# A change to a kernel

A Trainium2 kernel in raw Bass. Each change is traced through the code before it is run; then its result is given, and at the end why.

## The inputs

From the reference program:

~~~python
kernel_name = 'mk_conv_preact_d1_conv_nchw128_846b3b'
_drawn_inputs = setup_inputs
def setup_inputs(seed: int = 0):
    np.random.seed(seed)
    _w = jnp.asarray
    def _rec_inputs():
        import jax
        import jax.numpy as jnp
        _gk = jax.random.key(seed)
        x = -0.0001142 + 0.9999 * jax.random.normal(jax.random.fold_in(_gk, 1), (64, 128, 36, 100), jnp.float32)
        return x
    x = _rec_inputs()
    def _L0_conv_setup():
        import jax, jax.numpy as jnp
        import numpy as np
        B, C, H, W = (64, 128, 36, 100)
        KSZ = 9
        PAD = 4
        key = jax.random.key(seed)
        k1, k2 = jax.random.split(key, 2)
        x = jax.random.normal(k1, (B, C, H, W), dtype=jnp.float32)
        kernel = jax.random.normal(k2, (C, KSZ, 1, C), dtype=jnp.float32) * 0.02
        bias = jnp.zeros((C,), dtype=jnp.float32)
        return {'x': x, 'kernel': kernel, 'bias': bias}
    _L0_conv_all = _L0_conv_setup()
    _L0_conv_in = {k: v for k, v in _L0_conv_all.items() if k in ('kernel', 'bias', )}
    del _L0_conv_all
    return {
        "x": x,
        "L0_conv_kernel": _L0_conv_in["kernel"],
        "L0_conv_bias": _L0_conv_in["bias"],
    }
def setup_inputs(seed=0):
    import zlib
    import numpy as np
    out = dict(_drawn_inputs(seed))
    spreads = {'L0_conv_bias': (0.0, 0.1)}
    factors = {}
    for name, (base, spread) in spreads.items():
        noise = np.random.default_rng([zlib.crc32(name.encode()), seed]).standard_normal(out[name].shape)
        drawn = base * np.exp(spread * noise) if base else spread * noise
        out[name] = jnp.asarray(drawn.astype(out[name].dtype))
    for name, factor in factors.items():
        out[name] = (out[name] * factor).astype(out[name].dtype)
    return out
~~~

## The kernel

This version passes the check below. Parts that the changes do not touch are left out, as marked.

~~~python
import concourse.bass as bass
from concourse import mybir
from contextlib import ExitStack
def conv_scan_kernel(nc: bass.Bass, x: bass.AP, taps: bass.AP, bias: bass.AP, out: bass.AP):
    f32 = mybir.dt.float32
    f32r = mybir.dt.float32r
    ALU = mybir.AluOpType
    ACT = mybir.ActivationFunctionType
    IMAGES, C, H, W = x.shape
    TAPS = taps.shape[1]
    PAD = TAPS // 2
    NORM_GROUP = 4
    EPS = 1e-5
    G = 5
    GROUPS = -(-IMAGES // G)
    HALF = H // 2
    CHUNK = HALF // 2
    STATS_ROWS = (2, 2 + G)
    COLS = G * W
    U = W // 2
    PAIRS = TAPS // 2
    Q = W + 2 * PAD
    V = Q // 2
    STORED_ROWS = ((0, 6), (6, 9))
    YOUNG_SLOTS, OLD_SLOTS = 3, 5
    BN = CHUNK * W // 2
    OLD_AT = 2 * 2 * 6
    EVEN_W, ODD_W, SUM_W, LAST_W = 0, PAIRS, 2 * PAIRS, 3 * PAIRS
    WEIGHTS = 3 * PAIRS + 1
    CHAINS = ("young", "old")
    x_view = x.rearrange("b c h w -> c b (h w)")
    out_view = out.rearrange("b c h w -> c b (h w)")
    ALL = slice(0, G)
    MISSING = G * GROUPS - IMAGES
    FIRST = slice(MISSING, G)
    def first_image(g, images):
        return g * G - MISSING + images.start
    def columns(images, width):
        return slice(images.start * width, images.stop * width)
    ctx = ExitStack()
    with ctx:
        def sb(name, shape, dt=f32):
            return ctx.enter_context(nc.sbuf_tensor(name, shape, dt))
        def sem(name):
            return ctx.enter_context(nc.semaphore(name))
        def pair_of(make, name):
            return {c: make(f"{name}_{c}") for c in CHAINS}
        x_young = sb("x_young", [C, YOUNG_SLOTS, G, CHUNK * W])
        x_old = sb("x_old", [C, OLD_SLOTS, G, CHUNK * W])
        x_ring = {"young": (x_young, YOUNG_SLOTS), "old": (x_old, OLD_SLOTS)}
        w_high = sb("w_high", [C, WEIGHTS, C], f32r)
        w_low = sb("w_low", [C, WEIGHTS, C], f32r)
        bias_col = sb("bias_col", [C, 1])
        y = pair_of(lambda n: sb(n, [C, COLS]), "y")
        shared = pair_of(lambda n: sb(n, [C, G * U]), "shared")
        x_norm = pair_of(lambda n: sb(n, [C, COLS]), "x_norm")
        qd_row = sb("qd_row", [C, 2, G, Q])
        q_row, d_row = qd_row[:, 0, :, :], qd_row[:, 1, :, :]
        high = pair_of(lambda n: sb(n, [C, 2, 2, G, V], f32r), "high")
        low = pair_of(lambda n: sb(n, [C, 2, 2, G, V], f32r), "low")
        group_mean = sb("group_mean", [C, C])
        bn = sb("bn", [C, G, OLD_AT + 2 * 3])
# ... lines 63 to 67 left out
        stat = sb("stat", [C, 6, G])
        norm = pair_of(lambda n: sb(n, [C, 2, G]), "norm")
        norm_next = sb("norm_next", [C, 2, G])
        y_ps = pair_of(lambda n: ctx.enter_context(nc.psum_tensor(n, [C, 2, 512], f32)), "y_ps")
        sum_ps = pair_of(lambda n: ctx.enter_context(nc.psum_tensor(n, [C, 512], f32)), "sum_ps")
        stat_ps = ctx.enter_context(nc.psum_tensor("stat_ps", [C, 512], f32))
        mean_ps, variance_ps = stat_ps[:, 0:G], stat_ps[:, G:2 * G]
        unread_ps = ctx.enter_context(nc.psum_tensor("unread_ps", [C, 512], f32))
        spare = x_young[:, YOUNG_SLOTS - 1, :, :].rearrange("p g n -> p (g n)")
        w_raw = spare[:, 0:TAPS * C].rearrange("p (k o) -> p k o", k=TAPS)
        w_sum = spare[:, TAPS * C:(TAPS + PAIRS) * C].rearrange("p (k o) -> p k o", k=PAIRS)
        weights_loaded = sem("weights_loaded")
        first_loaded = pair_of(lambda n: [[sem(f"{n}{k}_{b}") for b in range(G)] for k in range(2)],
                               "first_loaded")
        chunk_loaded = pair_of(sem, "chunk_loaded")
        chunk_stored = pair_of(sem, "chunk_stored")
        mask_cleared = sem("mask_cleared")
        mask_ready = sem("mask_ready")
        pads_cleared = sem("pads_cleared")
        sums_made = sem("sums_made")
        high_made = sem("high_made")
        weights_ready = sem("weights_ready")
        sum_done = pair_of(sem, "sum_done")
        y_done = pair_of(sem, "y_done")
        shared_ready = pair_of(sem, "shared_ready")
        norm_ready = pair_of(sem, "norm_ready")
        y_ready = pair_of(sem, "y_ready")
        q_ready = pair_of(sem, "q_ready")
        d_ready = pair_of(sem, "d_ready")
        input_step = pair_of(sem, "input_step")
        high_ready = pair_of(sem, "high_ready")
        low_ready = pair_of(sem, "low_ready")
        row_final = pair_of(sem, "row_final")
        bn_taken = sem("bn_taken")
        base_taken = sem("base_taken")
        sum_taken = sem("sum_taken")
        stats_step = sem("stats_step")
        scales_handed = sem("scales_handed")
        mean_in = sem("mean_in")
        mean_out = sem("mean_out")
        var_in = sem("var_in")
        var_out = sem("var_out")
        var_eps = sem("var_eps")
        root_ready = sem("root_ready")
        block = ctx.enter_context(nc.Block())
        def chunk_of(chain, phase):
            ring, slots = x_ring[chain]
            return (phase if chain == "young" else phase - 2) % slots
        def x_row(chain, slot, r, images=ALL):
            ring, _ = x_ring[chain]
            return ring[:, bass.ds(slot, 1), images, bass.ds(r * W, W)].rearrange("p s g w -> p (s g) w")
        def by_image(a, images=ALL):
            return a[:, columns(images, W)].rearrange("p (g w) -> p g w", w=W)
        S0, V0, VN = PAD - 2, (PAD - 2) // 2, U + 1
        def by_parity(part, images):
            return qd_row[:, part, images, S0:S0 + 2 * VN].rearrange("p g (v two) -> p two g v", two=2)
        def operand(a, part, images):
            return a[:, :, part, images, V0:V0 + VN]
        Q_PART, D_PART = -1, 0
        ODD, EVEN = -1, 0
        STEPS = ("odd_high", "odd", "odd_low", "even", "even_high", "d_odd_high", "d_even_high",
                 "d_odd", "d_even", "d_odd_low", "even_low", "d_even_low")
        BEFORE_ALONE = {"young": 0, "old": HALF * (GROUPS - 1)}
        BEFORE_PAIRED = {"young": HALF, "old": 0}
        def at_step(c, n, step):
            return len(STEPS) * (n - 1 - BEFORE_ALONE[c]) + STEPS.index(step) + 1
        def paired(c, n):
            return n - BEFORE_PAIRED[c]
        STAT_STEPS = 11
        @block.sync
        def _(sp):
            def load(chain, images, phase, group, k, done):
                ring, slots = x_ring[chain]
                row = k * CHUNK + (HALF if chain == "old" else 0)
                sp.dma_start(
                    ring[:, bass.ds(phase % slots, 1), images, :].rearrange("p s g n -> p (s g) n"),
                    x_view[:, bass.ds(first_image(group, images), images.stop - images.start), row * W:(row + CHUNK) * W],
                ).then_inc(done, 16)
            def load_first(chain, k):
                for b in range(FIRST.start, FIRST.stop):
                    load(chain, slice(b, b + 1), k, 0, k, first_loaded[chain][k][b])
            load_first("old", 0)
            sp.dma_start(w_raw, taps.rearrange("c k one o -> c k (one o)")).then_inc(weights_loaded, 16)
            sp.dma_start(bias_col[:, :], bias.rearrange("(c one) -> c one", one=1)).then_inc(weights_loaded, 16)
            load_first("old", 1)
            load_first("young", 0)
            load_first("young", 1)
            STORED = 16 * len(STORED_ROWS)
            def store(chain, images, phase, group, k, first, end):
                ring, _ = x_ring[chain]
                row = k * CHUNK + (HALF if chain == "old" else 0)
                sp.dma_start(
                    out_view[:, bass.ds(first_image(group, images), images.stop - images.start),
                             (row + first) * W:(row + end) * W],
                    ring[:, bass.ds(chunk_of(chain, phase), 1), images, first * W:end * W]
                    .rearrange("p s g n -> p (s g) n"),
                ).then_inc(chunk_stored[chain], 16)
            def period(i, young, old, ahead):
                for k in range(2):
                    p = 2 * i + k
                    if ahead:
                        if isinstance(i, int) and p == 0:
                            sp.wait_ge(weights_ready, 1)
                        else:
                            sp.wait_ge(chunk_stored["young"], STORED * p)
                        load("young", ALL, p + 2, i + 1, k, chunk_loaded["young"])
                        if not isinstance(i, int) or p > 2:
                            sp.wait_ge(chunk_stored["old"], STORED * (p - 2))
                        load("old", ALL, p + 2, i + 1, k, chunk_loaded["old"])
                    for first, end in STORED_ROWS:
                        if young:
                            sp.wait_ge(row_final["young"], 1 + HALF * i + CHUNK * k + end)
                            store("young", young, p, i, k, first, end)
                        if old:
                            sp.wait_ge(row_final["old"], 1 + HALF * (i - 1) + CHUNK * k + end)
                            store("old", old, p, i - 1, k, first, end)
            period(0, FIRST, None, True)
            period(1, ALL, FIRST, True)
            with sp.Fori(2, GROUPS - 1) as i:
                period(i, ALL, ALL, True)
            period(GROUPS - 1, ALL, ALL, False)
            period(GROUPS, None, ALL, False)
            sp.wait_ge(chunk_stored["young"], STORED * 2 * GROUPS)
            sp.wait_ge(chunk_stored["old"], STORED * 2 * GROUPS)
        @block.gpsimd
        def _(pool):
            nc.gpsimd.memset(group_mean[:, :], 1.0 / NORM_GROUP).then_inc(mask_cleared, 1)
            blocks = group_mean[:, :].rearrange("p (a b) -> p a b", b=NORM_GROUP)
            pool.wait_ge(mask_cleared, 1)
            nc.gpsimd.affine_select(out=blocks, in_=blocks, compare_op=ALU.is_ge, fill=0.0, base=0,
                                    pattern=[[-NORM_GROUP, C // NORM_GROUP], [0, NORM_GROUP]],
                                    channel_multiplier=1).then_inc(mask_cleared, 1)
            pool.wait_ge(mask_cleared, 2)
            nc.gpsimd.affine_select(out=blocks, in_=blocks, compare_op=ALU.is_ge, fill=0.0,
                                    base=NORM_GROUP - 1,
                                    pattern=[[NORM_GROUP, C // NORM_GROUP], [0, NORM_GROUP]],
                                    channel_multiplier=-1).then_inc(mask_ready, 1)
        WARM_PRODUCTS = 4
        @block.tensor
        def _(pe):
            def products(bank, weight, moving, start=False, stop=False):
                return nc.tensor.matmul(bank, weight, moving, start=start, stop=stop,
                                        skip_group_check=True)
            def row(c, images, n, alone, stats_of=None):
# ... lines 212 to 214 left out
                def shared_sum(w, moving, start=False, stop=False):
                    for j in range(PAIRS):
                        last = products(total, w[:, SUM_W + j, :], moving[:, 1, 0, images, j:j + U],
                                        start and j == 0, stop and j == PAIRS - 1)
                    return last
                def last_tap(parity, w, moving, start=False):
                    products(y_of[parity], w[:, LAST_W, :], moving[:, parity, 0, images, PAIRS:PAIRS + U],
                             start)
                def differences(parity, w, moving, stop=False):
                    at = ODD_W if parity else EVEN_W
                    for j in range(PAIRS):
                        last = products(y_of[parity], w[:, at + j, :], moving[:, parity, 1, images, j:j + U],
                                        stop=stop and j == PAIRS - 1)
                    return last
                if alone:
                    def wait_for(step):
                        pe.wait_ge(input_step[c], at_step(c, n, step))
                    wait_for("odd_high")
                    shared_sum(w_high, high[c], start=True)
                    shared_sum(w_low, high[c])
                    last_tap(1, w_high, high[c], start=True)
                    last_tap(1, w_low, high[c])
                    wait_for("odd_low")
                    shared_sum(w_high, low[c], stop=True).then_inc(sum_done[c], 1)
                    last_tap(1, w_high, low[c])
                    if stats_of is not None:
                        average_means(stats_of)
                    wait_for("even_high")
                    last_tap(0, w_high, high[c], start=True)
                    last_tap(0, w_low, high[c])
                    wait_for("d_odd_high")
                    differences(1, w_high, high[c])
                    differences(1, w_low, high[c])
                    if stats_of is not None:
                        average_variances(stats_of)
                    wait_for("d_even_high")
                    differences(0, w_high, high[c])
                    wait_for("d_odd_low")
                    differences(1, w_high, low[c], stop=True).then_inc(y_done[c], 1)
                    differences(0, w_low, high[c])
                    wait_for("even_low")
                    last_tap(0, w_high, low[c])
                    wait_for("d_even_low")
                    differences(0, w_high, low[c], stop=True).then_inc(y_done[c], 1)
                    return
                pe.wait_ge(high_ready[c], 2 * paired(c, n) + Q_PART)
                shared_sum(w_high, high[c], start=True)
                for parity in (1, 0):
                    last_tap(parity, w_high, high[c], start=True)
                if stats_of is not None:
                    average_means(stats_of)
                shared_sum(w_low, high[c])
                for parity in (1, 0):
                    last_tap(parity, w_low, high[c])
                pe.wait_ge(low_ready[c], 2 * paired(c, n) + Q_PART)
                shared_sum(w_high, low[c], stop=True).then_inc(sum_done[c], 1)
                if stats_of is not None:
                    average_variances(stats_of)
                for parity in (1, 0):
                    last_tap(parity, w_high, low[c])
                pe.wait_ge(high_ready[c], 2 * paired(c, n) + D_PART)
                for parity in (1, 0):
                    differences(parity, w_high, high[c])
                for parity in (1, 0):
                    differences(parity, w_low, high[c])
                pe.wait_ge(low_ready[c], 2 * paired(c, n) + D_PART)
                for parity in (1, 0):
                    differences(parity, w_high, low[c], stop=True).then_inc(y_done[c], 1)
            def average_means(g):
                pe.wait_ge(mean_in, g)
                nc.tensor.matmul(mean_ps, group_mean[:, :], mean_var[:, :, 0],
                                 start=True, stop=True).then_inc(mean_out, 1)
            def average_variances(g):
                pe.wait_ge(var_in, g)
                nc.tensor.matmul(variance_ps, group_mean[:, :], stat[:, 1, :],
                                 start=True, stop=True).then_inc(var_out, 1)
            def stay_warm():
                for _ in range(WARM_PRODUCTS):
                    products(unread_ps[:, 0:2 * C], w_high[:, 0, :], w_high[:, 0:2, :], start=True, stop=True)
            pe.wait_ge(mask_ready, 1)
            average_means(1)
            average_variances(1)
            pe.wait_ge(weights_ready, 1)
            def period(i, young, old, ahead):
                for k in range(2):
                    with pe.Fori(0, CHUNK - 1) as r:
                        plain(i, k, r, young, old)
                    if k == 1 and ahead:
                        row("young", young, HALF * i + HALF, not old, i + 2)
                        if old:
                            row("old", old, HALF * (i - 1) + HALF, False)
                        else:
                            stay_warm()
                    else:
                        plain(i, k, CHUNK - 1, young, old)
            def plain(i, k, r, young, old):
                if young:
                    row("young", young, HALF * i + CHUNK * k + r + 1, not old)
                if old:
                    row("old", old, HALF * (i - 1) + CHUNK * k + r + 1, not young)
                if not (young and old):
                    stay_warm()
            period(0, FIRST, None, True)
            period(1, ALL, FIRST, True)
            with pe.Fori(2, GROUPS - 1) as i:
                period(i, ALL, ALL, True)
            period(GROUPS - 1, ALL, ALL, False)
            period(GROUPS, None, ALL, False)
        @block.scalar
        def _(act):
            def normalise(c, images, slot, r, scales):
                row = x_row(c, slot, r)
                scales = norm_next if scales == "next" else norm[scales]
                for b in range(images.start, images.stop):
                    last = nc.scalar.activation(by_image(x_norm[c])[:, b, :], row[:, b, :], ACT.Identity,
                                                scale=scales[:, 0, b:b + 1],
                                                bias=scales[:, 1, b:b + 1])
                last.then_inc(norm_ready[c], 1)
            def high_parts(c, images, n, alone=False):
                if alone:
                    act.wait_ge(input_step[c], at_step(c, n, "even_high"))
                    return
                for part, ready in ((0, q_ready), (1, d_ready)):
                    act.wait_ge(ready[c], paired(c, n))
                    nc.scalar.activation(operand(high[c], part, images), by_parity(part, images),
                                         ACT.Copy).then_inc(high_ready[c], 1)
            def hand_scales(g):
                if not isinstance(g, int) or g > 1:
                    nc.scalar.activation(norm["old"][:, :, :], norm["young"][:, :, :],
                                         ACT.Copy).then_inc(scales_handed, 1)
                    act.wait_ge(scales_handed, 2 * g - 2)
                if isinstance(g, int) and g > GROUPS:
                    return
                nc.scalar.activation(norm["young"][:, :, :], norm_next[:, :, :],
                                     ACT.Copy).then_inc(scales_handed, 1)
                act.wait_ge(scales_handed, 2 * g - 1)
            def share(c, images, n):
                act.wait_ge(sum_done[c], n)
                out = columns(images, U)
                nc.scalar.activation(shared[c][:, out], sum_ps[c][:, out], ACT.Identity,
                                     bias=bias_col[:, 0:1]).then_inc(shared_ready[c], 1)
            def roots(g):
                act.wait_ge(var_eps, g)
                nc.scalar.activation(stat[:, 3, :], stat[:, 2, :], ACT.Sqrt).then_inc(root_ready, 1)
            def sum_of(chunk, k, b, square, n):
                act.wait_ge(sum_taken, n)
                nc.scalar.activation(unused[:, :], chunk, ACT.Square if square else ACT.Identity,
                                     bias=minus_base[:, k, bass.ds(b, 1)],
                                     accum_out=sums[:, int(square), k, bass.ds(b, 1)]).then_inc(sum_taken, 1)
            def base_of(chunk, k, b):
                nc.scalar.activation(minus_base[:, k, bass.ds(b, 1)], chunk[:, 0:1], ACT.Copy,
                                     scale=-1.0).then_inc(base_taken, 1)
            def image_chunk(slot, b):
                return x_old[:, bass.ds(slot, 1), bass.ds(b, 1), :].rearrange("p s b n -> p (s b n)")
            act.wait_ge(sum_taken, 1)
            nc.scalar.activation(unused[:, 0:1], unused[:, 0:1], ACT.Sqrt)
            for k in range(2):
                for b in range(FIRST.start, FIRST.stop):
                    n = k * (G - MISSING) + b - MISSING
                    act.wait_ge(first_loaded["old"][k][b], 16)
                    base_of(image_chunk(k, b), k, b)
                    act.wait_ge(base_taken, n + 1)
                    sum_of(image_chunk(k, b), k, b, False, 2 * n + 1)
                    sum_of(image_chunk(k, b), k, b, True, 2 * n + 2)
            roots(1)
            act.wait_ge(weights_loaded, 32)
            act.wait_ge(pads_cleared, 1)
            act.wait_ge(stats_step, STAT_STEPS)
            normalise("young", FIRST, 0, 0, "next")
            high_parts("young", FIRST, 1, True)
# ... lines 385 to 387 left out
            def period(i, young, old, ahead):
                for k in range(2):
                    p = 2 * i + k
                    ny, no = HALF * i + CHUNK * k + 1, HALF * (i - 1) + CHUNK * k + 1
                    def step(r, y_next, o_next, stats=False, last_stats=False):
                        b = r - STATS_ROWS[0]
                        n = (p + 2) * G + b - 2 * MISSING
                        chunk = image_chunk((p + 2) % OLD_SLOTS, b) if stats else None
                        if young:
                            high_parts("young", young, ny + r + 1, not old)
                            share(*(("old", old, no + r) if old else ("young", young, ny + r + 1)))
                            if y_next:
                                normalise("young", young, *y_next)
                        if stats:
                            act.wait_ge(chunk_loaded["old"], 16 * (p + 1))
                            base_of(chunk, k, b)
                            act.wait_ge(base_taken, n + 1)
                            sum_of(chunk, k, b, False, 2 * n + 1)
                        if last_stats:
                            roots(i + 2)
                        if old:
                            high_parts("old", old, no + r + 1, not young)
                            share(*(("young", young, ny + r + 1) if young else ("old", old, no + r + 1)))
                        if o_next:
                            normalise("old", old, *o_next)
                        if stats:
                            sum_of(chunk, k, b, True, 2 * n + 2)
                    def rows(slot_phase, r, on, c):
                        return (chunk_of(c, slot_phase), r, c) if on else None
                    for first, end in ((0, STATS_ROWS[0]), STATS_ROWS):
                        with act.Fori(first, end) as r:
                            step(r, rows(p, r + 2, young, "young"), rows(p, r + 2, old, "old"),
                                 ahead and first > 0)
                    if k == 0:
                        for r in (CHUNK - 2, CHUNK - 1):
                            step(r, rows(p + 1, r + 2 - CHUNK, young, "young"),
                                 rows(p + 1, r + 2 - CHUNK, old, "old"))
                        continue
                    r = CHUNK - 2
                    step(r, None, None, False, ahead)
                    r = CHUNK - 1
                    if young and ahead:
                        act.wait_ge(stats_step, STAT_STEPS * (i + 2))
                        normalise("young", ALL, chunk_of("young", p + 1), 0, "next")
                    if young and not ahead:
                        normalise("old", young, chunk_of("old", p + 1), 0, "young")
                    if young and old:
                        share("old", old, no + r)
                    if young:
# ... lines 437 to 453 left out
        def _(dve):
            def clear(a):
                return nc.vector.memset(a, 0.0)
# ... lines 457 to 471 left out
            nc.vector.tensor_copy(w_high[:, SUM_W:SUM_W + PAIRS, :], w_sum)
            nc.vector.tensor_copy(w_high[:, LAST_W, :], w_raw[:, TAPS - 1, :]).then_inc(high_made, 1)
            dve.wait_ge(high_made, 1)
            def low_weights(at, n, full):
                return nc.vector.tensor_tensor(w_low[:, at:at + n, :], full,
                                               w_high[:, at:at + n, :].bitcast(f32), ALU.subtract)
# ... lines 478 to 482 left out
            low_weights(LAST_W, 1, w_raw[:, TAPS - 1:TAPS, :]).then_inc(weights_ready, 1)
            def bn_half(slot, k, b, half):
                at = 6 * (2 * k + half)
                return nc.vector.bn_stats(
                    bn[:, bass.ds(b, 1), at:at + 6].rearrange("p b s -> p (b s)"),
                    x_young[:, bass.ds(slot, 1), bass.ds(b, 1), half * BN:half * BN + BN]
                    .rearrange("p s b n -> p (s b n)"))
            def mean_of_sums(g):
                dve.wait_ge(sum_taken, 1 + 2 * 2 * (G * g - MISSING))
                nc.vector.tensor_scalar(sums_work[:, 0, :, :], sums[:, 0, :, :], 1.0 / (CHUNK * W), None,
                                        ALU.mult).then_inc(stats_step, 1)
            def square_of_sums(g):
                by_chunk = bn[:, :, OLD_AT:OLD_AT + 6].rearrange("p g (k s) -> p s k g", k=2)
                dve.wait_ge(stats_step, STAT_STEPS * (g - 1) + 1)
                nc.vector.tensor_tensor(sums_work[:, 1, :, :], sums[:, 0, :, :], sums_work[:, 0, :, :],
                                        ALU.mult).then_inc(stats_step, 1)
                nc.vector.tensor_tensor(by_chunk[:, 1, :, :], sums_work[:, 0, :, :], minus_base[:, :, :],
                                        ALU.subtract)
            def variance_of_sums(g):
                by_chunk = bn[:, :, OLD_AT:OLD_AT + 6].rearrange("p g (k s) -> p s k g", k=2)
                dve.wait_ge(stats_step, STAT_STEPS * (g - 1) + 2)
                nc.vector.tensor_tensor(by_chunk[:, 2, :, :], sums[:, 1, :, :], sums_work[:, 1, :, :],
                                        ALU.subtract).then_inc(stats_step, 1)
            def channel_stats(g):
                dve.drain()
                for b in range(G):
                    last = nc.vector.bn_aggr(mean_var[:, b, :], bn[:, b, :])
                last.then_inc(mean_in, 1)
            def group_variance(g):
                base = STAT_STEPS * (g - 1)
                dve.wait_ge(mean_out, g)
                nc.vector.tensor_tensor(stat[:, 4, :], mean_var[:, :, 0], mean_ps,
                                        ALU.subtract).then_inc(stats_step, 1)
                dve.wait_ge(stats_step, base + 4)
                nc.vector.tensor_tensor(stat[:, 5, :], stat[:, 4, :], stat[:, 4, :],
                                        ALU.mult).then_inc(stats_step, 1)
                dve.wait_ge(stats_step, base + 5)
                nc.vector.tensor_tensor(stat[:, 1, :], stat[:, 5, :], mean_var[:, :, 1],
                                        ALU.add).then_inc(var_in, 1)
            def variance_eps(g):
                dve.wait_ge(var_out, g)
                nc.vector.tensor_scalar(stat[:, 2, :], variance_ps, EPS, None,
                                        ALU.add).then_inc(var_eps, 1)
            def inverse_root(g):
                dve.wait_ge(root_ready, g)
                nc.vector.reciprocal(stat[:, 4, :], stat[:, 3, :]).then_inc(stats_step, 1)
            def its_square(g):
                dve.wait_ge(stats_step, STAT_STEPS * (g - 1) + 6)
                nc.vector.tensor_tensor(stat[:, 5, :], stat[:, 4, :], stat[:, 4, :],
                                        ALU.mult).then_inc(stats_step, 1)
            def times_variance(g):
                dve.wait_ge(stats_step, STAT_STEPS * (g - 1) + 7)
                nc.vector.tensor_tensor(stat[:, 3, :], stat[:, 5, :], stat[:, 2, :],
                                        ALU.mult).then_inc(stats_step, 1)
            def scale_and_shift(g):
                base = STAT_STEPS * (g - 1)
                dve.wait_ge(stats_step, base + 8)
                nc.vector.tensor_scalar(stat[:, 5, :], stat[:, 3, :], -0.5, 1.5, ALU.mult,
                                        ALU.add).then_inc(stats_step, 1)
                dve.wait_ge(stats_step, base + 9)
                nc.vector.tensor_tensor(norm_next[:, 0, :], stat[:, 4, :], stat[:, 5, :],
                                        ALU.mult).then_inc(stats_step, 1)
                dve.wait_ge(stats_step, base + 10)
                nc.vector.scalar_tensor_tensor(norm_next[:, 1, :], mean_ps, -1.0,
                                               norm_next[:, 0, :], ALU.mult, ALU.mult).then_inc(stats_step, 1)
            def finish_y(c, images, n):
                out = columns(images, U)
                y_at = y[c][:, columns(images, W)].rearrange("p (u two) -> p two u", two=2)
                dve.wait_ge(row_final[c], n)
                dve.wait_ge(shared_ready[c], n)
                dve.wait_ge(y_done[c], 2 * n + EVEN)
                nc.vector.tensor_tensor(y_at, y_ps[c][:, :, out],
                                        shared[c][:, None, out].to_broadcast([C, 2, out.stop - out.start]),
                                        ALU.add).then_inc(y_ready[c], 2)
            def final(c, images, slot, r, n):
                row = x_row(c, slot, r, images)
                nc.vector.scalar_tensor_tensor(row, by_image(y[c], images), 0.0, row, ALU.max,
                                               ALU.add).then_inc(row_final[c], 1)
            def low_part(c, images, n, part, count):
                dve.wait_ge(high_ready[c], 2 * paired(c, n) + count)
                nc.vector.tensor_tensor(operand(low[c], part, images), by_parity(part, images),
                                        operand(high[c], part, images).bitcast(f32),
                                        ALU.subtract).then_inc(low_ready[c], 1)
            def next_input(c, images, carry, n, before, result=None, between=()):
                between = [*between, *[()] * (6 - len(between))]
                def other(at):
                    for work in between[at]:
                        work()
# ... lines 571 to 574 left out
                if before:
                    dve.wait_ge(low_ready[before[0]], 2 * paired(before[0], before[2]) + Q_PART)
                dve.wait_ge(norm_ready[c], n)
                interior = q_row[:, images, PAD:PAD + W]
# ... lines 579 to 588 left out
                if before:
                    dve.wait_ge(low_ready[before[0]], 2 * paired(before[0], before[2]) + D_PART)
                nc.vector.tensor_tensor(d_row[:, images, S0:PAD + W], q_row[:, images, S0:PAD + W],
                                        q_row[:, images, S0 + 1:PAD + W + 1], ALU.subtract).then_inc(d_ready[c], 1)
                other(3)
                if result:
                    final(c, images, *result)
                other(4)
                low_part(c, images, n, 0, Q_PART)
                other(5)
            def finish_parity(c, images, n, parity):
                out = columns(images, U)
                y_at = y[c][:, columns(images, W)].rearrange("p (u two) -> p two u", two=2)
                dve.wait_ge(y_done[c], 2 * n + (ODD if parity else EVEN))
                nc.vector.tensor_tensor(y_at[:, parity, :], y_ps[c][:, parity, out],
                                        shared[c][:, out], ALU.add).then_inc(y_ready[c], 1)
            def input_alone(c, images, carry, n, finish_even=None):
                def done(step):
                    assert step == STEPS[done.count]
                    done.count += 1
                    return input_step[c], 1
                done.count = 0
                def wait_for(step):
                    dve.wait_ge(input_step[c], at_step(c, n, step))
                def sample(parity, place):
                    def of_parity(a):
                        return by_image(a, images).rearrange("p g (u two) -> p two g u", two=2)[:, parity, :, :]
                    if carry is None:
                        return nc.vector.tensor_copy(place, of_parity(x_norm[c]))
                    dve.wait_ge(y_ready[carry[0]], 2 * carry[1] + (ODD if parity else EVEN))
                    return nc.vector.scalar_tensor_tensor(place, of_parity(y[carry[0]]), 0.0,
                                                          of_parity(x_norm[c]), ALU.max, ALU.add)
                def high_place(parity):
                    return high[c][:, parity, 0, images, PAD // 2:PAD // 2 + U]
                def full_place(parity):
                    return q_row[:, images, PAD:PAD + W].rearrange("p g (u two) -> p two g u", two=2)[:, parity, :, :]
                def difference(parity, place):
                    right = (qd_row[:, 0, images, S0 + 1:S0 + 1 + 2 * VN]
                             .rearrange("p g (v two) -> p two g v", two=2))
                    return nc.vector.tensor_tensor(place[:, parity, :, :], by_parity(0, images)[:, parity, :, :],
                                                   right[:, parity, :, :], ALU.subtract)
                def low_of(part, parity):
                    return nc.vector.tensor_tensor(operand(low[c], part, images)[:, parity, :, :],
                                                   by_parity(part, images)[:, parity, :, :],
                                                   operand(high[c], part, images).bitcast(f32)[:, parity, :, :],
                                                   ALU.subtract)
                sample(1, high_place(1)).then_inc(*done("odd_high"))
                sample(1, full_place(1)).then_inc(*done("odd"))
                if finish_even:
                    finish_even()
                wait_for("odd")
                low_of(0, 1).then_inc(*done("odd_low"))
                sample(0, full_place(0)).then_inc(*done("even"))
                sample(0, high_place(0)).then_inc(*done("even_high"))
                wait_for("even")
                difference(1, operand(high[c], 1, images)).then_inc(*done("d_odd_high"))
                difference(0, operand(high[c], 1, images)).then_inc(*done("d_even_high"))
                difference(1, by_parity(1, images)).then_inc(*done("d_odd"))
                difference(0, by_parity(1, images)).then_inc(*done("d_even"))
                wait_for("d_odd")
                low_of(1, 1).then_inc(*done("d_odd_low"))
                low_of(0, 0).then_inc(*done("even_low"))
                wait_for("d_even")
                low_of(1, 0).then_inc(*done("d_even_low"))
            def row_alone(c, images, n, result, works=()):
                dve.wait_ge(row_final[c], n)
                dve.wait_ge(input_step[c], at_step(c, n, "d_even_low"))
                dve.wait_ge(shared_ready[c], n)
                finish_parity(c, images, n, 1)
                dve.wait_ge(norm_ready[c], n + 1)
                input_alone(c, images, (c, n), n + 1, lambda: finish_parity(c, images, n, 0))
                final(c, images, *result)
                for work in works:
                    work()
            for k in range(2):
                nc.vector.memset(bn[:, :, OLD_AT + 3 * k:OLD_AT + 3 * k + 1], float(CHUNK * W))
            dve.wait_ge(pads_cleared, 1)
            for k in range(2):
                for b in range(FIRST.start, FIRST.stop):
                    dve.wait_ge(first_loaded["young"][k][b], 16)
                    if k == 1 and b == FIRST.stop - 1:
                        for work in (mean_of_sums, square_of_sums, variance_of_sums):
                            work(1)
                    for half in range(2):
                        last = bn_half(k, k, b, half)
            last.then_inc(bn_taken, 1)
            dve.wait_ge(bn_taken, 1)
            for work in (channel_stats, group_variance, variance_eps, inverse_root, its_square,
                         times_variance, scale_and_shift):
                work(1)
            dve.wait_ge(norm_ready["young"], 1)
            input_alone("young", FIRST, None, 1)
            def period(i, young, old, ahead):
                for k in range(2):
                    p = 2 * i + k
                    ny, no = HALF * i + CHUNK * k + 1, HALF * (i - 1) + CHUNK * k + 1
                    def step(r, stats=False, last_stats=False):
                        b = r - STATS_ROWS[0]
                        def bn_of(half):
                            if half == 0:
                                dve.wait_ge(chunk_loaded["young"], 16 * (p + 1))
                            bn_half((p + 2) % YOUNG_SLOTS, k, b, half)
                        def stats_of(*works):
                            return [lambda work=work: work(i + 2) for work in works]
                        if not (young and old):
                            c, images, n = ("young", young, ny + r) if young else ("old", old, no + r)
                            works = ()
                            if stats:
                                works = [lambda: bn_of(0), lambda: bn_of(1)]
                            elif last_stats:
                                works = stats_of(mean_of_sums, square_of_sums, variance_of_sums, channel_stats,
                                                 group_variance, variance_eps, inverse_root, its_square,
                                                 times_variance, scale_and_shift)
# ... lines 702 to 704 left out
                        if stats:
                            between_young = ((), (), [lambda: bn_of(0)])
                            between_old = ((), (), [lambda: bn_of(1)])
                        elif last_stats:
                            between_young = ((), (), (), stats_of(mean_of_sums), stats_of(square_of_sums),
# ... lines 710 to 721 left out
                    if ahead:
                        with dve.Fori(0, STATS_ROWS[0]) as r:
                            step(r)
                        with dve.Fori(*STATS_ROWS) as r:
                            step(r, True)
# ... lines 727 to 736 left out
                    if young:
# ... lines 738 to 743 left out
                        if not old:
                            dve.wait_ge(input_step["young"], at_step("young", ny, "d_even_low"))
                        if ahead:
                            next_input("young", ALL, None, ny + 1, None)
# ... lines 748 to 752 left out
                    if young:
# ... lines 754 to 756 left out
                        else:
                            dve.wait_ge(low_ready["old"], 2 * no + D_PART)
                            dve.wait_ge(norm_ready["old"], no + 1)
                            input_alone("old", young, carry, no + 1)
# ... lines 761 to 766 left out
def kernel(x, L0_conv_kernel, L0_conv_bias):
# ... lines 768 to 773 left out
    for name, a in (("x", x), ("taps", L0_conv_kernel), ("bias", L0_conv_bias)):
        a = np.ascontiguousarray(a)
        arrays[f"in_{name}"] = a
        args.append(nc.dram_tensor(f"in_{name}", a.shape, mybir.dt.from_np(a.dtype), kind="ExternalInput").ap())
    out = nc.dram_tensor("out", arrays["in_x"].shape, mybir.dt.float32, kind="ExternalOutput").ap()
# ... lines 779 to 782 left out
~~~

## The check

Each version is built for the chip and then run in the instruction-level simulator with its race detector on. The run must end, and the outputs must be finite and agree with the reference within bounds. A version can fail by a data race, a semaphore race, a deadlock, NaN or inf, wrong values, a read of memory that it has not written, or a refusal by the build. The simulator fills memory that was never written with NaN and refuses most reads of bytes that still belong to an earlier tile. The race detector takes semaphore waits and drains, with what follows from them, as order. Queue order serves between TensorE's matmuls and transposes, except in the row-tile case below; on another engine it does not order a compute instruction's write after an earlier compute instruction's read, whatever the distance. It also counts as data races, when nothing orders them, two engines on one PSUM bank and 32-partition quadrant, reads included; two matmuls from different row tiles of one tiling mode into one bank and quadrant; and two Pool instructions in which different Q7 cores both read or both write the same 16 partitions, the cores being counted from each operand's start partition. A wait on an engine's compute instruction covers its earlier compute instructions. Most reads of SBUF or PSUM bytes last written under another tensor's name are refused, padding included.

## Change 1, to the kernel above

~~~diff
--- before.py
+++ after.py
@@ -95,6 +95,7 @@
         q_ready = pair_of(sem, "q_ready")
         d_ready = pair_of(sem, "d_ready")
         input_step = pair_of(sem, "input_step")
+        even_high_ready = pair_of(sem, "even_high_ready")
         high_ready = pair_of(sem, "high_ready")
         low_ready = pair_of(sem, "low_ready")
         row_final = pair_of(sem, "row_final")
@@ -125,12 +126,14 @@
             return a[:, :, part, images, V0:V0 + VN]
         Q_PART, D_PART = -1, 0
         ODD, EVEN = -1, 0
-        STEPS = ("odd_high", "odd", "odd_low", "even", "even_high", "d_odd_high", "d_even_high",
-                 "d_odd", "d_even", "d_odd_low", "even_low", "d_even_low")
+        STEPS = ("odd_high", "odd", "odd_low", "even", "d_odd_high", "d_even", "d_odd", "d_odd_low",
+                 "even_low", "d_even_low")
         BEFORE_ALONE = {"young": 0, "old": HALF * (GROUPS - 1)}
         BEFORE_PAIRED = {"young": HALF, "old": 0}
         def at_step(c, n, step):
-            return len(STEPS) * (n - 1 - BEFORE_ALONE[c]) + STEPS.index(step) + 1
+            return len(STEPS) * (lone(c, n) - 1) + STEPS.index(step) + 1
+        def lone(c, n):
+            return n - BEFORE_ALONE[c]
         def paired(c, n):
             return n - BEFORE_PAIRED[c]
         STAT_STEPS = 11
@@ -171,9 +174,14 @@
                         else:
                             sp.wait_ge(chunk_stored["young"], STORED * p)
                         load("young", ALL, p + 2, i + 1, k, chunk_loaded["young"])
-                        if not isinstance(i, int) or p > 2:
-                            sp.wait_ge(chunk_stored["old"], STORED * (p - 2))
-                        load("old", ALL, p + 2, i + 1, k, chunk_loaded["old"])
+                        if isinstance(i, int) and i == 0:
+                            if k == 0:
+                                for half in range(2):
+                                    load("old", ALL, 2 + half, 1, half, chunk_loaded["old"])
+                        else:
+                            if not isinstance(i, int) or p > 2:
+                                sp.wait_ge(chunk_stored["old"], STORED * (p - 2))
+                            load("old", ALL, p + 2, i + 1, k, chunk_loaded["old"])
                     for first, end in STORED_ROWS:
                         if young:
                             sp.wait_ge(row_final["young"], 1 + HALF * i + CHUNK * k + end)
@@ -239,7 +247,7 @@
                     last_tap(1, w_high, low[c])
                     if stats_of is not None:
                         average_means(stats_of)
-                    wait_for("even_high")
+                    pe.wait_ge(even_high_ready[c], 2 * lone(c, n) + Q_PART)
                     last_tap(0, w_high, high[c], start=True)
                     last_tap(0, w_low, high[c])
                     wait_for("d_odd_high")
@@ -247,7 +255,7 @@
                     differences(1, w_low, high[c])
                     if stats_of is not None:
                         average_variances(stats_of)
-                    wait_for("d_even_high")
+                    pe.wait_ge(even_high_ready[c], 2 * lone(c, n) + D_PART)
                     differences(0, w_high, high[c])
                     wait_for("d_odd_low")
                     differences(1, w_high, low[c], stop=True).then_inc(y_done[c], 1)
@@ -332,7 +340,11 @@
                 last.then_inc(norm_ready[c], 1)
             def high_parts(c, images, n, alone=False):
                 if alone:
-                    act.wait_ge(input_step[c], at_step(c, n, "even_high"))
+                    for part, step in ((0, "even"), (1, "d_even")):
+                        act.wait_ge(input_step[c], at_step(c, n, step))
+                        nc.scalar.activation(operand(high[c], part, images)[:, 0, :, :],
+                                             by_parity(part, images)[:, 0, :, :],
+                                             ACT.Copy).then_inc(even_high_ready[c], 1)
                     return
                 for part, ready in ((0, q_ready), (1, d_ready)):
                     act.wait_ge(ready[c], paired(c, n))
@@ -618,8 +630,6 @@
                     dve.wait_ge(y_ready[carry[0]], 2 * carry[1] + (ODD if parity else EVEN))
                     return nc.vector.scalar_tensor_tensor(place, of_parity(y[carry[0]]), 0.0,
                                                           of_parity(x_norm[c]), ALU.max, ALU.add)
-                def high_place(parity):
-                    return high[c][:, parity, 0, images, PAD // 2:PAD // 2 + U]
                 def full_place(parity):
                     return q_row[:, images, PAD:PAD + W].rearrange("p g (u two) -> p two g u", two=2)[:, parity, :, :]
                 def difference(parity, place):
@@ -632,23 +642,22 @@
                                                    by_parity(part, images)[:, parity, :, :],
                                                    operand(high[c], part, images).bitcast(f32)[:, parity, :, :],
                                                    ALU.subtract)
-                sample(1, high_place(1)).then_inc(*done("odd_high"))
+                sample(1, high[c][:, 1, 0, images, PAD // 2:PAD // 2 + U]).then_inc(*done("odd_high"))
                 sample(1, full_place(1)).then_inc(*done("odd"))
                 if finish_even:
                     finish_even()
                 wait_for("odd")
                 low_of(0, 1).then_inc(*done("odd_low"))
                 sample(0, full_place(0)).then_inc(*done("even"))
-                sample(0, high_place(0)).then_inc(*done("even_high"))
                 wait_for("even")
                 difference(1, operand(high[c], 1, images)).then_inc(*done("d_odd_high"))
-                difference(0, operand(high[c], 1, images)).then_inc(*done("d_even_high"))
+                difference(0, by_parity(1, images)).then_inc(*done("d_even"))
                 difference(1, by_parity(1, images)).then_inc(*done("d_odd"))
-                difference(0, by_parity(1, images)).then_inc(*done("d_even"))
                 wait_for("d_odd")
                 low_of(1, 1).then_inc(*done("d_odd_low"))
+                dve.wait_ge(even_high_ready[c], 2 * lone(c, n) + Q_PART)
                 low_of(0, 0).then_inc(*done("even_low"))
-                wait_for("d_even")
+                dve.wait_ge(even_high_ready[c], 2 * lone(c, n) + D_PART)
                 low_of(1, 0).then_inc(*done("d_even_low"))
             def row_alone(c, images, n, result, works=()):
                 dve.wait_ge(row_final[c], n)
~~~

### Trace

1. The hunks, in order.
 - A semaphore pair `even_high_ready` is added.
 - `STEPS` goes from 12 names to 10. `even_high` and `d_even_high` go, and `d_even` now stands before `d_odd`. `at_step` uses a new helper `lone`.
 - `block.sync`, period 0: both old loads (phases 2 and 3, slots 2 and 3 of `x_old`) are issued at `k == 0`. Both count on `chunk_loaded["old"]`.
 - TensorE, `alone` branch: two waits move from `input_step` to `even_high_ready`.
 - ScalarE `high_parts`, alone: one wait becomes two waits with two Copy activations into the even parity of `high`.
 - VectorE `input_alone`: `high_place` goes, the two even high writes go, and two waits on `even_high_ready` replace `wait_for("d_even")`.

2. The step list against the emission. `input_alone` now signals odd_high, odd, odd_low, even, d_odd_high, d_even, d_odd, d_odd_low, even_low, d_even_low. That is the order of the 10 names, so `assert step == STEPS[done.count]` holds. For young n=1, `at_step` gives "even" 4, "d_even" 6 and "d_even_low" 10. For n=2 "odd_high" gives 11. No printed wait still names a removed step.

3. Counts of `even_high_ready`. Each lone row increments it twice. With `Q_PART = -1` and `D_PART = 0`, row 1 waits for 1 then 2, and row 18 for 35 then 36. For old, IMAGES=64 and G=5 give GROUPS=13. BEFORE_ALONE is then 18*12 = 216, so the first lone old row 217 has lone 1 and waits for 1 and 2. One engine does the increments, one at a time, so the waits have a single source each.

4. Is the new activation operand covered and initialised? With PAD=4, W=100: S0=2, V0=1, U=50, VN=51. `by_parity(0)` at parity 0 reads columns 2, 4, ..., 102 of `q_row`, and the output takes v=1..51 of `high`. The old `high_place` wrote v=2..51. The extra v=1 comes from column 2, a pad column, which `low_of(0, 0)` in the passing kernel already reads. `act.wait_ge(pads_cleared, 1)` stands ahead of the first call. An SBUF to SBUF Copy into an f32r tile is the form already used by the paired `high_parts`, and ScalarE may read and write SBUF.

5. Can ScalarE overwrite `high` while TensorE still multiplies row n-1 from it? ScalarE waits for "even" of row n. VectorE issues that after `finish_even()`, whose `finish_parity` waits `y_done` at 2*(n-1)+EVEN, raised by the last matmul of row n-1. For D the wait "d_even" is later still. TensorE matmuls complete in order, as the Trainium skill's TensorE page states, so row n-1 is done. This closes.

6. Can VectorE rewrite `q_row` or `d_row` under ScalarE's reads? Before `low_of(0, 0)` it waits 2*lone-1 and before `low_of(1, 0)` 2*lone. Both ScalarE reads of row n are therefore complete before any write of row n+1, and the same holds for a following `next_input`. `low_of(0, 0)` reads ScalarE's Q half after its wait, and `low_of(1, 0)` the D half after its own. The d_row even write "d_even" precedes "d_odd" on VectorE, and `wait_for("d_odd")` covers it.

7. Do the new waits close a cycle? In period 0, ScalarE step r runs `high_parts` for ny+r+1 and then `share` for that row. `high_parts` needs "even" and "d_even", which need `norm_ready` and the previous row's `y_done`; the previous row's share came earlier. TensorE raises `sum_done` after "odd_low", before the even wait. At the row with statistics (n=18), `average_means` waits `mean_in` 2. VectorE gives that in the works after `input_alone(18)`, which needs ScalarE's two activations, and these come ahead of `roots(2)`. `var_out` follows once TensorE passes 35 and "d_odd_high", and `roots` can then proceed. No cycle appears. The ScalarE lines for the first lone old row are left out, so that call is not checked.

8. The old loads. At i=0, k=0, SP waits `weights_ready`, loads young phase 2, then runs `load("old", ALL, 2 + half, 1, half, chunk_loaded["old"])` for half 0 and 1. Slots are 2 and 3, image rows start at 18 and 27, and group 1 begins at image 4. `first_image` gives 1*5-1 = 4. Slots 2 and 3 of 5 have no earlier occupant, since the first group used 0 and 1. Addresses and final counts (32) match the old code.

9. Is the shared semaphore still sound? The consumer is ScalarE: `act.wait_ge(chunk_loaded["old"], 16 * (p + 1))`, which is 16 at p=0 (rows 2..6 of k=0) and 32 at p=1. It then reads `image_chunk(2, b)` in `base_of` and `sum_of`. Each DMA adds 16, and nothing stands between the two issues on SP.

10. What did the former code have between them? At k=1 SP first met `sp.wait_ge(chunk_stored["young"], STORED * p)`, that is 32. This needs the stores of young chunk 0, which need `row_final` up to 1+9. Those rows need ScalarE to have run its steps 2..6, past the wait for 16. So the first old load had reached 16 and been consumed before the second was issued. The change moves the second load ahead of that wait, and no other wait replaces it.

11. Does queue order rescue the wait for 16? The Trainium skill's DMA page says a DMA runs on up to 16 engines that finish independently, each posting its own +1, and that two DMAs in flight sharing one semaphore can let the first wait pass before the first DMA has fully landed. It also says completion is not first-in first-out per issuing engine. Hence 16 can be made up of increments from phase 2 and phase 3, and ScalarE could read slot 2 early. The increments of both DMAs can meet the one wait.

12. Other sharings, for contrast. `weights_loaded` is waited at 32, the total of its two loads. `chunk_stored` is waited at multiples of 32 that equal everything issued so far. `first_loaded` has a semaphore per image and chunk. In period 1 (p=2) the branch is the former one: SP has waited for 64 on young stores, which lies after both old loads were consumed at 32. Only period 0 is affected. The young loads keep their spacing.

13. Weighing. The rearranged even high parts hold in counts, order and operands. The fault is in period 0 of `block.sync`: two unordered DMA increments on `chunk_loaded["old"]` with a wait for 16 while both may be in flight. This lack of order is in the program on every schedule and is met in the first group's rows. The stale read of slot 2 is its consequence and only possible. The forecast is a semaphore race.

Verdict before the run: it fails with a semaphore race (chance of passing: 8 in 100).

### Result

The version failed with a semaphore race.

~~~text
SemaphoreRace: Activation (I-7185) waits for semaphore $122 chunk_loaded_old >= 16, which can be met by SP (I-72) (incremented it to 16) and also by SP (I-73) (incremented it to 32): on hardware the wait may pass after either.
~~~

## Trying a fix

Steps 9 to 11 found it: I-72 and I-73 are the phase 2 and 3 loads, raising chunk_loaded_old to 16 and 32, and I-7185 waits for 16. A period 0 wait for 32 counts both, keeps both early issues and leaves every later total unchanged.

~~~diff
--- before.py
+++ after.py
@@ -412,5 +412,6 @@
                                 normalise("young", young, *y_next)
                         if stats:
-                            act.wait_ge(chunk_loaded["old"], 16 * (p + 1))
+                            both_at_once = isinstance(i, int) and i == 0
+                            act.wait_ge(chunk_loaded["old"], 32 if both_at_once else 16 * (p + 1))
                             base_of(chunk, k, b)
                             act.wait_ge(base_taken, n + 1)
~~~

Both loads are issued before any store of period 0, so waiting for 32 closes no cycle. The increment to 48 follows the wait for 64 on young stores, which depends on rows behind ScalarE's period 0 waits. Later counts stay 16 * (p + 1). The remaining risk is a fault hidden behind this one, chiefly in the even_high_ready handover at the first lone old row, whose ScalarE call is left out. That weighs lightly. Chance of passing: 88 in 100.

The patched version passed the check.

The run confirms that the semaphore race is gone and that nothing else fails the check; the patched version was not run on a chip. The patch cures the fault: 32 is the total issued when the wait is reached, so both increments are counted. Both early loads stay. What it gives up is that the period 0 statistics on slot 2 now also wait for phase 3 to land in slot 3.

## Why change 1 failed

The deciding rule is the message's: a wait must not be met with the help of an increment that it does not count. An increment that a wait leaves uncounted is safe when it is ordered after the wait or after the increments counted. Before the change the young-store wait of 32 gave the first of these orders. The Trainium skill's DMA page bears on the second: DMAs in flight on one semaphore can fill each other's count, so a chip could read slot 2 before its load has landed (not run).

The trace in hindsight. Steps 9 to 11 decided it and hold. The counts recompute: `STORED` is 32, slots are 2 and 3, image rows 18 and 27, first image 4, and period 1 waits for 64 at k=0.

Step 7 rests partly on left-out lines, since the VectorE call that runs the last statistics is not printed, and it says itself that the ScalarE lines for the first lone old row are unseen. Step 5 is stated too widely: the call `input_alone("old", young, carry, no + 1)` passes no `finish_even`, so for the first lone old row (217) the `y_done` wait that it names is not there, and the order against TensorE's reads of row 216 rests on other waits, some of them perhaps in left-out lines. The patched version keeps the even-high copies and their semaphore waits as the change wrote them. Its pass therefore agrees with steps 2 to 7, in the simulator only, and tests none of those hunks alone.

To carry over. When a change issues a DMA earlier, find the wait that used to stand between it and the previous DMA on the same semaphore, and check that a consumer waiting for the first count cannot be met by increments of the second.
